# A change to a kernel

A Trainium2 kernel in raw Bass. Each change is traced through the code before it is run; then its result is given, and at the end why.

## The inputs

From the reference program:

~~~python
kernel_name = 'mk_decoder_postln_d4_seqx_r8_9e5bbc'
~~~

The reference program's inputs, by name, type and shape:

~~~text
x: float32 [4, 256, 256]
ctx_2048: float32 [4, 256, 256]
itok_BxS_13_99985: int32 [4, 256]
L0_attn_norm_scale: float32 [256]
L0_attn_split_scale: float32 [256]
L0_attn_Wq: float32 [256, 256]
L0_attn_Wk: float32 [128, 256]
L0_attn_Wv: float32 [128, 256]
L0_attn_Wo: float32 [256, 256]
L0_xattn_W_fc: float32 [256, 256]
L0_xattn_b_fc: float32 [256]
L0_xattn_W_q: float32 [256, 256]
L0_xattn_b_q: float32 [256]
L0_xattn_W_k: float32 [256, 256]
L0_xattn_b_k: float32 [256]
L0_xattn_W_v: float32 [256, 256, 1, 1]
L0_xattn_b_v: float32 [256]
L0_ffn_SU_ug: float32 [256]
L0_ffn_SU_dp: float32 [1024]
L0_ffn_Wscale_ug: float32 [2048]
L0_ffn_Wscale_dp: float32 [256]
L0_ffn_W_up: float32 [1024, 256]
L0_ffn_W_gate: float32 [1024, 256]
L0_ffn_W_down: float32 [256, 1024]
L1_attn_Wq: float32 [256, 256]
L1_attn_Wk: float32 [256, 256]
L1_attn_Wv: float32 [256, 256]
L1_attn_Wo: float32 [256, 256]
L1_xattn_Wh: float32 [2, 128, 128]
L1_xattn_wg_w: float32 [256, 256]
L1_xattn_wo_w: float32 [256, 256]
L1_xattn_gn_gamma: float32 [256]
L1_xattn_gn_beta: float32 [256]
L1_ffn_w1: float32 [1024, 256]
L1_ffn_b1: float32 [1024]
L1_ffn_w2: float32 [256, 1024]
L1_ffn_b2: float32 [256]
L2_attn_norm_w: float32 [256]
L2_attn_W_skip: float32 [256, 512]
L2_attn_W_in: float32 [256, 512]
L2_attn_conv_w: float32 [4, 1, 512]
L2_attn_conv_b: float32 [512]
L2_attn_W_delta_1: float32 [512, 128]
L2_attn_W_delta_2: float32 [128, 512]
L2_attn_b_delta_2: float32 [512]
L2_attn_W_B: float32 [512, 16]
L2_attn_W_C: float32 [512, 16]
L2_attn_A_log: float32 [512, 16]
L2_attn_W_D: float32 [512]
L2_attn_W_out: float32 [512, 256]
L2_xattn_Wq: float32 [256, 256]
L2_xattn_bq: float32 [256]
L2_xattn_Wkv: float32 [256, 512]
L2_xattn_bkv: float32 [512]
L2_xattn_Wp: float32 [256, 256]
L2_xattn_bp: float32 [256]
L2_ffn_gate_w: float32 [8, 256]
L2_ffn_w_up: float32 [704, 256]
L2_ffn_w_gate: float32 [704, 256]
L2_ffn_w_down: float32 [256, 704]
L2_ffn_up_A: float32 [8, 16, 256]
L2_ffn_up_B: float32 [8, 704, 16]
L2_ffn_gate_A: float32 [8, 16, 256]
L2_ffn_gate_B: float32 [8, 704, 16]
L2_ffn_down_A: float32 [8, 16, 704]
L2_ffn_down_B: float32 [8, 256, 16]
L3_attn_W_qkv: float32 [256, 768]
L3_attn_b_qkv: float32 [768]
L3_attn_W_out: float32 [256, 256]
L3_attn_b_out: float32 [256]
L3_ffn_gate_weight: float32 [64, 256]
L3_ffn_w_gate: float32 [64, 256, 96]
L3_ffn_w_up: float32 [64, 256, 96]
L3_ffn_w_down: float32 [64, 96, 256]
~~~

## The kernel

This version passes the check below. Parts that the changes do not touch are left out, as marked.

~~~python
from contextlib import ExitStack
import math
import numpy as np
import concourse.bass as bass
from concourse import mybir
from concourse.alu_op_type import AluOpType as ALU
ACT = mybir.ActivationFunctionType
F32 = mybir.dt.float32
BF16 = mybir.dt.bfloat16
I32 = mybir.dt.int32
AX = mybir.AxisListType
P = 128
B, S, D = 4, 256, 256
T = B * S
TILES = T // P
DC = D // P
HALF = 512
HALVES = T // HALF
# ... lines 19 to 24 left out
    chunks = -(-k // P)
# ... lines 26 to 83 left out
                "wbc": by_rows(np.tile(np.concatenate([a["L2_attn_W_B"], a["L2_attn_W_C"]], 1), (1, 3))),
# ... lines 85 to 130 left out
    def sem(self, name):
        if name not in self.sems:
            self.sems[name] = self.nc.alloc_semaphore(name)
            self.base[name] = 0
        return self.sems[name]
# ... lines 136 to 145 left out
    def link(self, eng, name, ins):
        s = self.sem(name)
        self.base[name] += 1
        ins.then_inc(s, 1)
        eng.wait_ge(s, self.base[name])
# ... lines 151 to 154 left out
def project(k, label, n, products, evacuate, on_sync=None, on_pool=None, on_dve=None, on_act=None,
            before=None):
# ... lines 157 to 159 left out
    filled, by_act, by_dve = k.sem("banks_filled"), k.sem("banks_emptied_by_act"), k.sem("banks_emptied_by_dve")
# ... lines 161 to 177 left out
        def _(act):
            if before is not None:
                before[1](act)
            for g in filter(by_scalar, range(n)):
                act.wait_ge(filled, f0 + g + 1)
                evacuate(g, k.bank(g % 8), nc.scalar, True).then_inc(by_act, 1)
            if on_act is not None:
                on_act(act)
        @block.vector
        def _(dve):
            if before is not None:
                before[2](dve)
            if on_dve is not None:
                on_dve(dve)
            for g in (g for g in range(n) if not by_scalar(g)):
                dve.wait_ge(filled, f0 + g + 1)
                evacuate(g, k.bank(g % 8), nc.vector, False).then_inc(by_dve, 1)
        if on_sync is not None:
            @block.sync
            def _(sp):
                on_sync(sp)
        if on_pool is not None:
            @block.gpsimd
            def _(pool):
                on_pool(pool)
# ... lines 203 to 205 left out
def copy(nc, on_act, out, in_):
    if on_act:
        return nc.scalar.activation(out, in_, ACT.Copy)
    return nc.vector.tensor_copy(out, in_)
def scaled(nc, on_act, out, in_, scale, bias=None):
    if on_act:
        return nc.scalar.activation(out, in_, ACT.Identity, bias=0.0 if bias is None else bias, scale=scale)
# ... lines 213 to 217 left out
        return nc.scalar.activation(out, in_, ACT.Identity, bias=bias)
# ... lines 219 to 221 left out
        return nc.scalar.activation(out, in_, ACT.Relu, bias=bias)
    return nc.vector.tensor_scalar(out, in_, bias, 0.0, ALU.add, ALU.max)
def features_out(w, xT, chunks=DC):
    def products(g, bank):
        m, half = divmod(g, HALVES)
        cols = slice(half * HALF, (half + 1) * HALF)
        return [(bank, w[:, c, m * P:(m + 1) * P], xT[:, c, cols], c == 0, c == chunks - 1, False)
                for c in range(chunks)]
    return products
def rows_out(w, xT, width, chunks=DC):
    def products(g, bank):
        return [(bank[:, :width], xT[:, c, g * P:(g + 1) * P], w[:, c, :], c == 0, c == chunks - 1, False)
                for c in range(chunks)]
    return products
def turned(k, src):
    def products(g, bank):
        c, half = divmod(g, HALVES)
        return [(bank[:, i * P:(i + 1) * P], src[:, half * 4 + i, c * P:(c + 1) * P], k.identity[:, :],
                 True, True, True) for i in range(4)]
    return products
def half_of(g):
    m, half = divmod(g, HALVES)
    return m, slice(half * HALF, (half + 1) * HALF)
def bias_into_residual(k, bias):
    for i in range(TILES):
        last = k.nc.gpsimd.tensor_tensor(k.X[:, i, :], k.X[:, i, :], bias, ALU.add)
    return last
def layernorm_in(k, label, products, times=1.0, out_scale=None, rows=None, eps=1e-5, turned_out=None,
                 follow=None):
# ... lines 251 to 333 left out
        def _(pool):
            for i in range(TILES):
                pool.wait_ge(var_ready, v0 + i + 1)
                nc.gpsimd.tensor_tensor(rstd[:, i:i + 1], var[:, i:i + 1], k.minus_half[:, :],
                                        ALU.pow).then_inc(rstd_ready, 1)
# ... lines 339 to 352 left out
            def _(sp):
                for i in range(TILES):
                    sp.wait_ge(norm_done, n0 + i + 1)
                    sp.dma_start(store[i], rows[:, i, :]).then_inc(k.sem("stored"), 16)
                sp.wait_ge(k.sem("stored"), 16 * TILES)
    for s in names:
        k.passed(s, TILES)
def attention(k, label, units, per_row, scores, values, ends, n_act=3, n_of=4, row_banks=1,
              chunks=lambda u: 2, turn_back=None):
# ... lines 362 to 365 left out
        k.sem(s) for s in names)
    s0, m0, e0, t0, pa0, pd0, v0, r0, rc0, rt0 = (k.at(s) for s in names)
    mx, probs, probsT = k.mx, k.probs, k.probsT
    on_act = lambda u: u % n_of == n_act
# ... lines 370 to 487 left out
def head_sums_divided(k, heads, hd, out, first=0, slot=None):
# ... lines 489 to 497 left out
        c, cols = half_of(g)
# ... lines 499 to 504 left out
        def _(act):
            for i in range(TILES // 2):
                last = nc.scalar.activation(dst[:, i, :], src[:, i, :], ACT.Square, accum_out=k.ssq[:, i:i + 1])
            last.then_inc(k.sem("half_squared"), 1)
            act.wait_ge(k.sem("factors_ready"), k.at("factors_ready") + 1)
            for i in range(TILES // 2):
                nc.scalar.activation(dst[:, i, :], src[:, i, :], ACT.Copy, scale=k.inv[:, i:i + 1])
# ... lines 512 to 524 left out
        def _(pool):
            pool.wait_ge(k.sem("power_base"), k.at("power_base") + 1)
            nc.gpsimd.tensor_tensor(k.powered[:, :], k.inv[:, :], k.powers[:, :], ALU.pow)\
                .then_inc(k.sem("power_done"), 1)
# ... lines 529 to 548 left out
        scale = k.sb(ctx, "l0_scale", [P, DC])
# ... lines 550 to 552 left out
            k.link(dve, "dve_step", nc.vector.tensor_tensor(scale[:, :], norm, split, ALU.mult))
            power(k, dve, nc.vector.tensor_scalar(k.inv[:, :], k.ssq[:, :], 1.0 / D, None, ALU.mult))
            k.link(dve, "dve_step", nc.vector.tensor_scalar(k.inv[:, :], k.powered[:, :], 1e-8, None, ALU.add))
# ... lines 556 to 590 left out
        def _(dve):
            steps(dve)
def swiglu(k, label, n, products, out, gate_scale=lambda g: 1.0, up_scale=lambda g: 1.0, first=None, mask=None,
# ... lines 594 to 598 left out
    with nc.Block(label) as block:
        @block.tensor
        def _(pe):
            for g in range(n):
                if g >= 4:
                    pe.wait_ge(gated_ready, d0 + g - 3)
                for out_, lhsT, rhs, start, stop in products(g, k.bank(2 * (g % 4)), k.bank(2 * (g % 4) + 1)):
                    last = nc.tensor.matmul(out_, lhsT, rhs, start=start, stop=stop, skip_group_check=True)
                last.then_inc(ready, 1)
        @block.scalar
        def _(act):
            for g in range(n):
                act.wait_ge(ready, g0 + g + 1)
                if g >= 4:
                    act.wait_ge(gated_ready, d0 + g - 3)
                nc.scalar.activation(k.gated[:, g % 4, :], k.bank(2 * (g % 4)), ACT.Silu,
                                     scale=gate_scale(g)).then_inc(silu_ready, 1)
        @block.vector
        def _(dve):
            if first is not None:
                first(dve)
            for g in range(n):
                dve.wait_ge(silu_ready, s0 + g + 1)
                nc.vector.scalar_tensor_tensor(out(g), k.bank(2 * (g % 4) + 1), up_scale(g), k.gated[:, g % 4, :],
                                               ALU.mult, ALU.mult).then_inc(gated_ready, 1)
                if mask is not None:
                    dve.wait_ge(gated_ready, d0 + g + 1)
                    nc.vector.tensor_tensor(out(g), out(g), mask(g), ALU.mult)
        if on_sync is not None:
            @block.sync
            def _(sp):
                on_sync(sp)
# ... lines 631 to 637 left out
        last = scaled(k.nc, on_act, out[:, parity, c, cols], bank, k.half_heads[:, parity:parity + 1],
                      bias[:, parity, c:c + 1])
    return last
def attention16(k, label, q, kk, v1, out, mask=None, bias=None, out_into_residual=False):
# ... lines 642 to 647 left out
        k.sem(s) for s in names)
    s0, m0, e0, t0, pa0, pd0, v0, r0, rc0, rt0 = (k.at(s) for s in names)
    on_act = lambda p: p % 2 == 1
    acts = lambda p: (p + 1) // 2
    chunks = lambda p: 1 if mask is not None and p // 8 % 2 == 0 else 2
# ... lines 653 to 666 left out
    with nc.Block(f"{label}_attention") as block:
        @block.tensor
        def _(pe):
            def score(i):
# ... lines 671 to 678 left out
                for parity in range(2):
                    for r in range(2):
                        at = 64 * (four % 2) + 32 * r
                        last = nc.tensor.matmul(score_bank(2 * i + r)[:, parity * S:parity * S + n],
                                         q[at:at + 32, parity, c, row * P:(row + 1) * P],
                                         kk[at:at + 32, c, b * S:b * S + n], start=mask is None, stop=True,
                                         skip_group_check=True)
                        if parity == 1:
                            last.then_inc(s_ready, 1)
            def turn(p):
# ... lines 689 to 731 left out
        def _(dve):
# ... lines 733 to 737 left out
            for p in range(pairs + 6):
# ... lines 739 to 749 left out
                if p >= 13 and p % 8 == 5:
# ... lines 751 to 754 left out
                    nc.vector.tensor_copy(turn_back[:, row % 2, :HALF], k.bank(row_bank(row))).then_inc(row_copied, 1)
# ... lines 756 to 759 left out
        def _(act):
            for p in range(pairs + 2):
# ... lines 762 to 770 left out
                if p >= 2 and on_act(p - 2):
# ... lines 772 to 774 left out
                    nc.scalar.activation(*turned_probs(p - 2), ACT.Copy).then_inc(by_act, 1)
        @block.gpsimd
        def _(pool):
            added_bias = bias_into_residual(k, bias)
            if out_into_residual:
                k.link(pool, "pool_step", added_bias)
                for row in range(TILES):
                    pool.wait_ge(row_done, r0 + row + 1)
                    nc.gpsimd.tensor_tensor(k.X[:, row, :], k.X[:, row, :], out[:, row, :], ALU.add)
# ... lines 784 to 825 left out
def l0_ffn(k, w):
    nc, inter = k.nc, 1024
    chunks = inter // P
    wug, wd, had = w("wug", DC), w("wd", chunks), w("had")
    su, sd, sc, sc_down = (w(n) for n in ("su", "sd", "sc", "sc_down"))
    with ExitStack() as ctx:
# ... lines 832 to 845 left out
        project(k, "l0f_hadamard_w", chunks // 2,
# ... lines 847 to 849 left out
                on_dve=steps)
# ... lines 851 to 863 left out
        project(k, "l0f_hadamard_x", 4,
                lambda g, bank: [(bank, had, ab[:, g // 2, half_of(g)[1]], True, True, False)],
                lambda g, bank, eng, on_act: scaled(nc, on_act, z[:, g // 2, half_of(g)[1]], bank, 1.0 / 16 / 64),
                on_dve=across)
# ... lines 868 to 918 left out
def l1_xattn(k, w):
# ... lines 920 to 923 left out
    with ExitStack() as ctx:
        qT, kT = k.sb(ctx, "l1x_qT", [P, heads, T]), k.sb(ctx, "l1x_kT", [P, heads, T])
        v, gate = k.sb(ctx, "l1x_v", [P, TILES, D]), k.sb(ctx, "l1x_gate", [P, DC, T])
# ... lines 927 to 956 left out
            k.link(dve, "dve_step", nc.vector.tensor_tensor(flat, flat, m, ALU.mult))
            k.link(dve, "dve_step", nc.vector.scalar_tensor_tensor(flat, flat, -1.0, flat, ALU.mult, ALU.max))
# ... lines 959 to 964 left out
        def with_gamma(i, bank):
            for c in range(DC):
                last = nc.scalar.activation(yT[:, c, i * P:(i + 1) * P], bank[:, c * P:(c + 1) * P], ACT.Identity,
                                            scale=gamma[:, c:c + 1], bias=beta[:, c:c + 1])
# ... lines 969 to 975 left out
def quantise_rows(k, label, src, width, weights_mean, qrows, alpha):
# ... lines 977 to 983 left out
    with nc.Block(label) as block:
        @block.scalar
        def _(act):
            for i in range(TILES):
                ins = nc.scalar.activation(k.squares[:, :width], src[:, i, :], ACT.Square, accum_out=k.ssq[:, i:i + 1])
                if i + 1 < TILES:
                    k.link(act, "act_step", ins)
            ins.then_inc(squared, 1)
            for i in filter(by_act, range(TILES)):
                act.wait_ge(added, d0 + i + 1)
                nc.scalar.activation(qrows[:, i, :], k.wide[:, i % 2, :width], ACT.Copy, bias=-ROUND).then_inc(taken, 1)
# ... lines 995 to 1002 left out
            k.link(dve, "dve_step", nc.vector.tensor_scalar(s[:, 1, :], k.powered[:, :], width ** -0.5, None, ALU.mult))
            k.link(dve, "dve_step", nc.vector.tensor_tensor(s[:, 2, :], s[:, 0, :], s[:, 1, :], ALU.mult))
            k.link(dve, "dve_step", nc.vector.tensor_scalar(s[:, 2, :], s[:, 2, :], 1e-5, None, ALU.max))
            k.link(dve, "dve_step", nc.vector.reciprocal(s[:, 3, :], s[:, 2, :]))
            k.link(dve, "dve_step", nc.vector.tensor_scalar(s[:, 3, :], s[:, 3, :], 127.0, None, ALU.mult))
            k.link(dve, "dve_step", nc.vector.tensor_tensor(s[:, 3, :], s[:, 3, :], s[:, 1, :], ALU.mult))
            k.link(dve, "dve_step", nc.vector.tensor_scalar(alpha[:, :], s[:, 2, :], weights_mean, 1.0 / 127,
                                                            ALU.mult, ALU.mult))
# ... lines 1011 to 1023 left out
        def _(pool):
            pool.wait_ge(k.sem("power_base"), k.at("power_base") + 1)
            nc.gpsimd.tensor_tensor(k.powered[:, :], k.inv[:, :], k.powers[:, :], ALU.pow)\
                .then_inc(k.sem("power_done"), 1)
# ... lines 1028 to 1033 left out
def l1_ffn(k, w):
    nc, inter = k.nc, 1024
    chunks = inter // P
    w1, w2, b1, b2 = w("w1", DC), w("w2", chunks), w("b1"), w("b2")
    with ExitStack() as ctx:
# ... lines 1039 to 1049 left out
            def _(act):
                nc.scalar.activation(sign1[:, :, :], w1, ACT.Sign)
                nc.scalar.activation(sign2[:, :, :], w2, ACT.Sign)
            @block.vector
            def _(dve):
                for n, wn in enumerate((w1, w2)):
                    nc.vector.tensor_reduce(sums[:, n:n + 1], wn, AX.XY, ALU.add, apply_absolute_value=True)
# ... lines 1057 to 1059 left out
        def turn(q, qT, n_chunks):
            def products(g, bank):
                half_bank = bank.bitcast(BF16)
                blocks = [(g * 8 + n) for n in range(8)]
                return [(half_bank[:, n * P:(n + 1) * P], q[:, blk % TILES, blk // TILES * P:(blk // TILES + 1) * P],
                         k.identity_bf[:, :], True, True, True) for n, blk in enumerate(blocks)]
# ... lines 1066 to 1069 left out
        def first(g, bank):
# ... lines 1071 to 1088 left out
def l3_attn(k, w):
# ... lines 1090 to 1092 left out
    with ExitStack() as ctx:
# ... lines 1094 to 1116 left out
        project(k, "l3_q", 4, features_out(wq, k.XT),
                lambda g, bank, eng, on_act: alternate_heads(k, on_act, qT, *half_of(g), bank, bq4), on_pool=v_bias)
        attention16(k, "l3", qT, kT, v1, o, mask, bias=bo)
        turn_rows(k, "l3_o_turned", o, oT)
        layernorm_in(k, "l3_out", rows_out(wo, oT, D))
def l3_xattn(k, w):
    nc, experts, per_expert = k.nc, 4, 12500 // 4
    with ExitStack() as ctx:
        k.gated = k.sb(ctx, "l3x_gated", [P, 4, HALF])
# ... lines 1126 to 1128 left out
        def choose(dve):
            dve.wait_ge(ids_loaded, 16)
            for e in range(experts):
                if e == 0:
                    ins = nc.vector.tensor_scalar(own[:, e, :], ids[:, :], float(per_expert), None, ALU.is_lt)
                else:
                    ins = nc.vector.tensor_scalar(own[:, e, :], ids[:, :], float(e * per_expert), None, ALU.is_ge)
                k.link(dve, "dve_step", ins)
            for e in range(1, experts - 1):
                k.link(dve, "dve_step", nc.vector.tensor_tensor(own[:, e, :], own[:, e, :], own[:, e + 1, :],
                                                                ALU.subtract))
            nc.vector.engine_nop().then_inc(k.sem("l3x_chosen"), 1)
        names = ("filled", "silu_ready", "gated_ready", "masked")
        filled, silu_ready, gated_ready, masked = (k.sem("l3x_" + n) for n in names)
        units = experts * DC * HALVES
        with nc.Block("l3x_up") as block:
            @block.tensor
            def _(pe):
                for g in range(units):
                    e, rest = divmod(g, 4)
                    m, cols = half_of(rest)
                    if g >= 8:
                        pe.wait_ge(gated_ready, g - 7)
                    for c in range(DC):
                        last = nc.tensor.matmul(k.bank(g % 8), k.ctxT[:, c, e * S + m * P:e * S + (m + 1) * P],
                                                k.XT[:, c, cols], start=c == 0, stop=c == DC - 1,
                                                skip_group_check=True)
                    last.then_inc(filled, 1)
            @block.scalar
            def _(act):
                for g in range(units):
                    act.wait_ge(filled, g + 1)
                    if g >= 4:
                        act.wait_ge(gated_ready, g - 3)
                    nc.scalar.activation(k.gated[:, g % 4, :], k.bank(g % 8), ACT.Silu).then_inc(silu_ready, 1)
            @block.vector
            def _(dve):
                choose(dve)
                for g in range(units):
                    e, rest = divmod(g, 4)
                    m, cols = half_of(rest)
                    dve.wait_ge(silu_ready, g + 1)
                    nc.vector.tensor_tensor(h[:, e, m, cols], k.bank(g % 8), k.gated[:, g % 4, :],
                                            ALU.mult).then_inc(gated_ready, 1)
            @block.gpsimd
            def _(pool):
                pool.wait_ge(k.sem("l3x_chosen"), 1)
                for g in range(units):
                    e, rest = divmod(g, 4)
                    m, cols = half_of(rest)
                    pool.wait_ge(gated_ready, g + 1)
                    nc.gpsimd.tensor_tensor(h[:, e, m, cols], h[:, e, m, cols], own[:, e, cols],
                                            ALU.mult).then_inc(masked, 1)
            @block.sync
            def _(sp):
                sp.dma_start(ids[:, :], k.token_ids).then_inc(ids_loaded, 16)
        def down(i, bank):
            return [(bank[:, :D], h[:, e, m, i * P:(i + 1) * P], k.ctxT[:, m, e * S:(e + 1) * S],
                     e == 0 and m == 0, e == experts - 1 and m == DC - 1, False)
                    for e in range(experts) for m in range(DC)]
        router = k.w_next("router", DC)
        def logits(j, bank):
            return [(bank[:, D:D + 64], k.XT[:, c, j * P:(j + 1) * P], router[:, c, :], c == 0, c == DC - 1)
                    for c in range(DC)]
        def logits_out(j, bank):
            return nc.scalar.activation(k.logits[:, j, :], bank[:, D:D + 64], ACT.Copy)
        layernorm_in(k, "l3x_out", down, follow=(k.next_loaded, logits, logits_out))
def l2_attn(k, w):
    nc, chunks, states = k.nc, 4, 16
    wsi, wd1, wout = w("wsi", DC), w("wd1", chunks), w("wout", chunks)
    wd2, wbc, conv, alog = w("wd2"), w("wbc", chunks), w("conv", chunks), w("alog", chunks)
    norm, conv_b, bd2, dskip, pick = (w(n) for n in ("norm", "conv_b", "bd2", "dskip", "pick"))
    with ExitStack() as ctx:
# ... lines 1202 to 1208 stand in the diff
        bc = k.sb(ctx, "l2_bc", [96, T])
        bc3 = k.sb(ctx, "l2_bc3", [96, T], BF16)
        pick_bf = k.sb(ctx, "l2_pick", [96, 32], BF16)
# ... lines 1212 to 1217 stand in the diff
            k.link(dve, "dve_step", nc.vector.memset(k.powers[:, :], -0.5))
            power(k, dve, nc.vector.tensor_scalar(k.inv[:, :], k.ssq[:, :], 1.0 / D, 1e-5, ALU.mult, ALU.add))
            k.link(dve, "dve_step", nc.vector.tensor_copy(k.inv[:, :], k.powered[:, :]))
        rms_rows(k, "l2_rms", k.X, xn, finish)
# ... lines 1222 to 1289 stand in the diff
        b_spread, c_spread, b_copied, c_copied, driven, decay_ready, scanned, by_dve, by_pool, summed, gated = (
            k.sem("l2_" + n) for n in names)
        padded = xpad[:, :, :, :].rearrange("p c b t -> p (c b t)")
        b_copy = padded[:, :2 * HALF].rearrange("p (n t) -> p n t", n=2)
        c_copy = padded[:, 2 * HALF:4 * HALF].rearrange("p (n t) -> p n t", n=2)
        steps = [(half, n) for half in range(HALVES) for n in range(states)]
        last_step, by_pool_chunk = len(steps) - 1, chunks - 1
        yT = flat(area[0])
        b_bank, c_bank, decay_bank, sum_bank = k.bank(0), k.bank(1), lambda c: k.bank(2 + c % 2), lambda c: k.bank(4 + c)
        with nc.Block("l2_scan") as block:
            @block.tensor
            def _(pe):
                def spread_b(i):
                    if i:
                        pe.wait_ge(b_copied, i)
                    half, n = steps[i]
                    nc.tensor.matmul(b_bank, pick_bf[:, n:n + 1].broadcast_to([96, P]),
                                     bc3[:, half * HALF:(half + 1) * HALF], start=True, stop=True).then_inc(b_spread, 1)
                def spread_c(i):
                    if i:
                        pe.wait_ge(c_copied, i)
                        pe.wait_ge(by_dve, 3 * i)
                    half, n = steps[i]
                    nc.tensor.matmul(c_bank, pick_bf[:, states + n:states + n + 1].broadcast_to([96, P]),
                                     bc3[:, half * HALF:(half + 1) * HALF], start=True, stop=True).then_inc(c_spread, 1)
                def sums(i, c):
# ... lines 1316 to 1322 left out
                    nc.tensor.matmul(sum_bank(c), k.identity[:, :], drive[:, (4 * i + c) % 8, :], start=n == 0,
                                     stop=n == states - 1, skip_group_check=True).then_inc(summed, 1)
# ... lines 1325 to 1339 left out
            def _(pool):
                def drives(i):
                    pool.wait_ge(b_copied, i + 1)
                    half = steps[i][0]
                    for c in range(chunks):
                        if i >= 2:
                            pool.wait_ge(summed, 4 * i - 7 + c)
                        nc.gpsimd.tensor_tensor(drive[:, (4 * i + c) % 8, :], dx[:, c, half * HALF:(half + 1) * HALF],
                                                b_copy[:, i % 2, :], ALU.mult).then_inc(driven, 1)
                drives(0)
                for i in range(len(steps)):
# ... lines 1351 to 1354 left out
                    nc.gpsimd.tensor_tensor(drive[:, (4 * i + by_pool_chunk) % 8, :], state[:, by_pool_chunk, :],
                                            c_copy[:, i % 2, :], ALU.mult).then_inc(by_pool, 1)
            @block.scalar
            def _(act):
                def copy_b(i):
# ... lines 1360 to 1362 left out
                    nc.scalar.activation(b_copy[:, i % 2, :], b_bank, ACT.Copy).then_inc(b_copied, 1)
                def copy_c(i):
# ... lines 1365 to 1367 left out
                    nc.scalar.activation(c_copy[:, i % 2, :], c_bank, ACT.Copy).then_inc(c_copied, 1)
                def decays(i, c):
# ... lines 1370 to 1372 left out
                    source = delta[:, c, half * HALF:(half + 1) * HALF].rearrange("p (b t) -> p b t", b=2)
                    nc.scalar.activation(decay_bank(c).rearrange("p (b t) -> p b t", b=2)[:, :, 1:], source[:, :, 1:],
                                         ACT.Exp, scale=a_neg[:, c, n:n + 1]).then_inc(decay_ready, 1)
# ... lines 1376 to 1387 left out
            def _(dve):
# ... lines 1389 to 1422 left out
                dve.wait_ge(gated, HALVES * chunks)
# ... lines 1424 to 1428 left out
def l2_xattn(k, w):
# ... lines 1430 to 1433 left out
    with ExitStack() as ctx:
# ... lines 1435 to 1459 left out
        on_act = lambda g: g < turns or g % 2 == 0
# ... lines 1461 to 1465 left out
        def wait_for_copied(eng, g):
            if on_act(g):
                eng.wait_ge(copied_by_act, acts(g))
            else:
                eng.wait_ge(copied_by_dve, g + 1 - acts(g))
        with nc.Block("l2x_prepare") as block:
            @block.tensor
            def _(pe):
                def rows_of(g, xT, w_):
# ... lines 1475 to 1477 left out
                    last.then_inc(filled, 1)
                def turn(g, i, rows, at):
# ... lines 1480 to 1485 left out
                for g in range(16, 20):
# ... lines 1487 to 1491 left out
                    last.then_inc(filled, 1)
                pe.wait_ge(k_split, 6)
                pe.wait_ge(pads_cleared, 2)
                for g in range(20, 28):
# ... lines 1496 to 1499 left out
                    last.then_inc(filled, 1)
                pe.wait_ge(q_rounded, 2)
                for g in range(28, 36):
# ... lines 1503 to 1506 left out
                    last.then_inc(filled, 1)
                pe.wait_ge(v_rounded, 1)
                for g in range(36, 38):
# ... lines 1510 to 1514 left out
                    last.then_inc(filled, 1)
            def evacuate(eng, g):
                eng.wait_ge(filled, g + 1)
# ... lines 1518 to 1530 left out
            def _(act):
                def split(n, half):
# ... lines 1533 to 1536 left out
                    nc.scalar.activation(k_part(n, half), of_tiles(kk, half), ACT.Copy).then_inc(k_split, 1)
# ... lines 1538 to 1554 left out
            def _(pool):
                for g in range(16):
                    pool.wait_ge(copied_by_act, g + 1)
                    rows = (kk if g < 8 else q)[:, g % 8, :]
                    nc.gpsimd.tensor_tensor(rows, rows, bk if g < 8 else bq, ALU.add).then_inc(biased, 1)
                pool.wait_ge(v_scale, 1)
                nc.gpsimd.tensor_tensor(vT[:, :, :], vT[:, :, :], v_inv[:, :].unsqueeze(2).broadcast_to([P, DC, T]),
                                        ALU.mult).then_inc(v_scaled, 1)
            @block.vector
            def _(dve):
                def scales(x, m, inv_, factor):
                    k.link(dve, "dve_step", nc.vector.tensor_reduce(m, x, AX.X, ALU.max, apply_absolute_value=True))
                    k.link(dve, "dve_step", nc.vector.tensor_scalar(m, m, factor / 127, 1e-8, ALU.mult, ALU.max))
                    ins = nc.vector.reciprocal(inv_, m)
                    if factor != 1.0:
                        k.link(dve, "dve_step", ins)
                        ins = nc.vector.tensor_scalar(inv_, inv_, factor, None, ALU.mult)
# ... lines 1572 to 1577 left out
                    k.link(dve, "dve_step", scales(x, of_groups(k_s, half), of_groups(inv, half), 1.0))
                    k.link(dve, "dve_step", nc.vector.tensor_tensor(x, x, spread(inv, half), ALU.mult))
                    k.link(dve, "dve_step", nc.vector.tensor_scalar(x, x, ROUND, -ROUND, ALU.add, ALU.add))
                    nc.vector.tensor_tensor(x, x, spread(k_s, half), ALU.mult).then_inc(k_scaled, 1)
                for n in range(2):
                    for half in range(2):
                        x = of_tiles(kk, half)
                        dve.wait_ge(k_split, 2 * n + half + 1)
                        nc.vector.tensor_tensor(x, x, k_part(n, half), ALU.subtract).then_inc(k_rest, 1)
# ... lines 1587 to 1589 left out
                    k.link(dve, "dve_step", scales(x, of_groups(q_s, half), of_groups(inv, half), hd ** -0.5))
                    k.link(dve, "dve_step", nc.vector.tensor_tensor(x, x, spread(inv, half), ALU.mult))
# ... lines 1592 to 1601 left out
        units, lag = TILES * heads, 7
# ... lines 1603 to 1609 left out
        def wait_for_landed(eng, u):
            eng.wait_ge(turned_into[u // 2 % 3], 16 * (u // 6 + 1))
        with nc.Block("l2x_attention") as block:
            @block.gpsimd
            def _(pool):
                bias_into_residual(k, bp)
# ... lines 1616 to 1678 left out
                        k.link(dve, "dve_step", nc.vector.reciprocal(k.recip[:, :], sums[:, tile % 2, :]))
# ... lines 1680 to 1684 left out
            def _(act):
                for i in range(units + 4):
                    if i < units:
                        tile, h = divmod(i, heads)
                        if by_dma(i):
                            act.wait_ge(max_taken, i + 1)
                            nc.scalar.activation(mx[:, i % 4, 1:2], mx[:, i % 4, 0:1], ACT.Copy, bias=LOG_255,
                                                 scale=q_s[:, i:i + 1]).then_inc(bias_by_act, 1)
# ... lines 1693 to 1702 left out
                    if i >= 3 and i - 3 < units and not by_dma(i - 3):
# ... lines 1704 to 1707 left out
                        nc.scalar.activation(pT_of(u), k.bank(6).bitcast(BF16)
                                             .rearrange("p (c t) -> p c t", c=TILES), ACT.Copy).then_inc(turned_copied, 1)
            @block.sync
            def _(sp):
                for u in range(1, units, 2):
                    sp.wait_ge(rounded, u + 1)
                    if u >= 6:
                        sp.wait_ge(added, u - 5)
                    sp.dma_start(pT_of(u), whole[:, u % 4, :], transpose=True).then_inc(turned_into[u // 2 % 3], 16)
# ... lines 1717 to 1720 left out
def l2_ffn(k, w):
    nc, experts, rank, hidden = k.nc, 8, 16, 704
    chunks = -(-hidden // P)
# ... lines 1724 to 1728 left out
    with ExitStack() as ctx:
# ... lines 1730 to 1757 left out
        units = HALVES * chunks
# ... lines 1759 to 1761 left out
        with nc.Block("l2f_experts") as block:
            @block.tensor
            def _(pe):
# ... lines 1765 to 1771 left out
                def base_products(u):
                    m, rows = u % chunks, rows_of[u % chunks]
                    for n, wb in enumerate((wu, wg)):
                        for c in range(DC):
                            last = nc.tensor.matmul(k.bank(first_pair(u) + n)[:rows, :], wb[:, c, m * P:m * P + rows],
                                                    k.XT[:, c, half_cols(u)], start=c == 0, stop=False,
                                                    skip_group_check=True)
                    last.then_inc(base_filled, 1)
                def lora_products(u, r, at):
                    m, rows = u % chunks, rows_of[u % chunks]
                    for n, wb in enumerate((ub, gb)):
                        last = nc.tensor.matmul(k.bank(at + n)[:rows, :], wb[:, m * P:m * P + rows],
                                                low_of[:, r, n, half_cols(u)], start=r == 1, stop=True,
                                                skip_group_check=True)
# ... lines 1786 to 1811 left out
                for h in range(2):
                    last = nc.tensor.matmul(k.bank(7)[:, h * 8:(h + 1) * 8], by_seq[:, h * P:(h + 1) * P],
                                            k.identity[:8, :8], start=True, stop=True, is_transpose=True,
                                            skip_group_check=True)
# ... lines 1816 to 1849 left out
            def _(dve):
# ... lines 1851 to 1859 left out
                k.link(dve, "dve_step", nc.vector.tensor_copy(index_f[:, :, :], index[:, :, :]))
# ... lines 1861 to 1869 left out
                nc.vector.tensor_reduce(mx[:, :], k.bank(6)[:8, :S], AX.X, ALU.max, negate=True).then_inc(seq_max, 1)
# ... lines 1871 to 1888 left out
                    k.link(dve, "dve_step", nc.vector.scalar_tensor_tensor(
                        down[:, cols], k.bank(7), 2.0, mask[:, 1, cols], ALU.mult, ALU.mult))
# ... lines 1891 to 1933 left out
            def _(pool):
                for u in range(units):
                    m, rows, ring = u % chunks, rows_of[u % chunks], u % 2
                    pool.wait_ge(first_weighed, u + 1)
                    pool.wait_ge(second_weighed, u + 1)
                    nc.gpsimd.tensor_tensor(mixed[:rows, m, half_cols(u)], ch[:rows, 0, ring, :],
                                            ch[:rows, 1, ring, :], ALU.add).then_inc(mixed_added, 1)
# ... lines 1941 to 1988 left out
    numbers, token_past, earlier = w("numbers"), w("token"), w("earlier")
# ... lines 1990 to 1994 left out
        p, top, tmp = sb("p", [P, TILES, experts]), sb("top", [P, TILES, 8]), sb("tmp", [P, chosen, experts])
# ... lines 1996 to 2002 left out
        block = sb("block", [P, TILES, chosen])
# ... lines 2004 to 2083 left out
            def _(act):
                act.wait_ge(max_ready, 1)
                for i in range(TILES):
                    nc.scalar.activation(p[:, i, :], k.logits[:, i, :], ACT.Exp, bias=mx[:, i:i + 1]).then_inc(exp_ready, 1)
                act.wait_ge(numbers_ready, 1)
                for i in range(TILES):
                    act.wait_ge(by_block, i + 1)
                    nc.scalar.activation(in_block[:, i, :, :], in_block[:, i, :, :], ACT.Copy,
                                         scale=token1[:, i:i + 1]).then_inc(scaled_ready, 1)
            @block_.gpsimd
            def _(pool):
                nc.gpsimd.memset(ones_bf[:, :], 1.0)
                nc.gpsimd.tensor_copy(earlier_bf[:, :], earlier).then_inc(ones_ready, 1)
                nc.gpsimd.tensor_copy(numbers16[:, :, :], numbers.unsqueeze(2).broadcast_to([P, P, chosen]))
                nc.gpsimd.tensor_scalar(token1[:, :], token, 1.0, None, ALU.add).then_inc(numbers_ready, 1)
            @block_.sync
            def _(sp):
                sp.dma_start(k.moe_rows.rearrange("(i p) d -> p i d", p=P), k.X[:, :, :]).then_inc(rows_stored, 16)
# ... lines 2102 to 2136 left out
            def _(pool):
                pool.wait_ge(rows_stored, 16)
                for b in range(blocks):
                    if b >= x_ring:
                        pool.wait_ge(x_turned, b - x_ring + 1)
                    nc.gpsimd.indirect_dma_start(
                        rows[:, b % x_ring, :], None, k.moe_rows,
                        bass.IndirectOffsetOnAxis(token_ids[:, b:b + 1], 0)).then_inc(gathered[b % x_ring], 16)
# ... lines 2145 to 2302 left out
            def _(sp):
                for i in range(TILES):
                    sp.wait_ge(normed, i + 1)
                    sp.dma_start(k.store[i], k.X[:, i, :]).then_inc(k.sem("stored"), 16)
                sp.wait_ge(k.sem("stored"), 16 * TILES)
# ... lines 2308 to 2316 left out
        k.psum = ctx.enter_context(nc.psum_tensor("psum", [P, 8, HALF], F32))
        k.bank = lambda i: k.psum[:, i, :]
# ... lines 2319 to 2340 left out
        first, later = k.sem("inputs_loaded"), k.sem("context_loaded")
        with nc.Block("start") as block:
            @block.sync
            def _(sp):
                sp.dma_start(k.X[:, :, :], x).then_inc(first, 16)
                sp.dma_start(k.consts[:, :], consts).then_inc(first, 16)
                load(sp, 0)
                sp.dma_start(k.ctxT[:, :, :], ctxT).then_inc(later, 16)
                sp.wait_ge(first, 32)
            @block.vector
            def _(dve):
                nc.vector.memset(k.minus_half[:, :], -0.5)
                nc.vector.memset(k.ones[:, :], 1.0)
                dve.wait_ge(first, 32)
                nc.vector.tensor_copy(k.identity_bf[:, :], k.identity[:, :])
# ... lines 2356 to 2358 left out
                def _(sp):
                    if n + 1 < len(STAGES):
                        load(sp, n + 1)
                    if stage in packs:
                        sp.wait_ge(loaded[n % 2], 16 * loads[n % 2])
                    if n == 1:
                        sp.wait_ge(later, 16)
# ... lines 2366 to 2380 left out
    cols = lambda v: v.reshape(T, D).T.reshape(DC, P, T).transpose(1, 0, 2)
# ... lines 2382 to 2394 left out
    ins = {name: nc.dram_tensor(name, v.shape, mybir.dt.from_np(v.dtype), kind="ExternalInput").ap()
           for name, v in arrays.items()}
# ... lines 2397 to 2402 left out
~~~

## The check

Each version is built for the chip and then run in the instruction-level simulator with its race detector on. The run must end, and the outputs must be finite and agree with the reference within bounds. A version can fail by a data race, a semaphore race, a deadlock, NaN or inf, wrong values, a read of memory that it has not written, or a refusal by the build. The simulator fills memory that was never written with NaN and refuses most reads of bytes that still belong to an earlier tile.

## Change 1, to the kernel above

~~~diff
--- before.py
+++ after.py
@@ -1202,7 +1202,6 @@
         area = [k.sb(ctx, f"l2_area{i}", [P, chunks * T]) for i in range(4)]
         xpad = k.sb(ctx, "l2_xpad", [P, chunks, B, 3 + S])
         xn = area[0][:, :TILES * D].rearrange("p (i d) -> p i d", d=D)
-        xnT = area[0][:, TILES * D:].rearrange("p (c t) -> p c t", t=T)
         flat = lambda t: t[:, :].rearrange("p (c t) -> p c t", t=T)
         delta, gate, x, tmp = (flat(a) for a in area)
         dx = tmp
@@ -1212,6 +1211,7 @@
         d1 = k.sb(ctx, "l2_d1", [P, T])
         a_neg = k.sb(ctx, "l2_a_neg", [P, chunks, states])
         drive, state = k.sb(ctx, "l2_drive", [P, 8, HALF]), k.sb(ctx, "l2_state", [P, chunks, HALF])
+        xnT = drive[:, :4, :].rearrange("p n t -> p (n t)").rearrange("p (c t) -> p c t", c=DC)
         def finish(dve):
             nc.vector.memset(xpad[:, :, :, 0:3], 0.0)
             nc.vector.tensor_copy(pick_bf[:, :], pick[0:96, :])
@@ -1222,68 +1222,119 @@
         project(k, "l2_turned", DC * HALVES, turned(k, xn),
                 lambda g, bank, eng, on_act: scaled(nc, on_act, xnT[:, g // 2, half_of(g)[1]], bank,
                                                     norm[:, g // 2:g // 2 + 1]))
-        into = lambda first: lambda g, bank: features_out(wsi, xnT)(g + HALVES * first, bank)
-        project(k, "l2_in", HALVES * chunks, into(chunks),
-                lambda g, bank, eng, on_act: copy(nc, on_act, xpad[:, g // 2, 2 * (g % 2):2 * (g % 2) + 2, 3:],
-                                                  bank.rearrange("p (b t) -> p b t", b=2)))
-        convolved = k.sem("l2_convolved")
-        def convolve(dve):
-            for c in range(chunks):
-                out = tmp[:, c, :].rearrange("p (b t) -> p b t", b=B)
-                k.link(dve, "dve_step", nc.vector.tensor_scalar(out, xpad[:, c, :, 0:S], conv[:, c, 0:1], None,
-                                                                ALU.mult))
-                for j in range(1, 4):
-                    ins = nc.vector.scalar_tensor_tensor(out, xpad[:, c, :, j:j + S], conv[:, c, j:j + 1], out,
-                                                         ALU.mult, ALU.add)
-                    if j < 3:
-                        k.link(dve, "dve_step", ins)
-                ins.then_inc(convolved, 1)
-        def activate(act):
-            for c in range(chunks):
-                act.wait_ge(convolved, c + 1)
-                nc.scalar.activation(x[:, c, :], tmp[:, c, :], ACT.Silu, bias=conv_b[:, c:c + 1])
-        project(k, "l2_skip", HALVES * chunks, into(0),
-                lambda g, bank, eng, on_act: nc.scalar.activation(gate[:, g // 2, half_of(g)[1]], bank, ACT.Silu),
-                on_dve=convolve, on_act=activate)
-        def small(g, bank):
-            cols = slice(g % 2 * HALF, (g % 2 + 1) * HALF)
-            if g < 2:
-                return [(bank, wd1[:, c, :], x[:, c, cols], c == 0, c == chunks - 1, False) for c in range(chunks)]
-            return [(bank[:96, :], wbc[:, c, :], x[:, c, cols], c == 0, c == chunks - 1, False)
-                    for c in range(chunks)]
-        def small_out(g, bank, eng, on_act):
-            cols = slice(g % 2 * HALF, (g % 2 + 1) * HALF)
-            return copy(nc, on_act, d1[:, cols], bank) if g < 2 else copy(nc, on_act, bc[:, cols], bank[:96, :])
-        project(k, "l2_delta1_bc", 4, small, small_out)
-        def split_bc(dve):
-            k.link(dve, "dve_step", nc.vector.tensor_copy(bc3[:, :], bc[:, :]))
-            k.link(dve, "dve_step", nc.vector.tensor_tensor(bc[:, :], bc[:, :], bc3[:, :], ALU.subtract))
-            nc.vector.tensor_copy(bc3[32:64, :], bc[32:64, :])
-            k.link(dve, "dve_step", nc.vector.tensor_copy(bc3[64:96, :], bc[64:96, :]))
-            k.link(dve, "dve_step", nc.vector.tensor_tensor(bc[64:96, :], bc[64:96, :], bc3[64:96, :], ALU.subtract))
-            nc.vector.tensor_copy(bc3[64:96, :], bc[64:96, :])
-        def z_out(g, bank, eng, on_act):
-            c, cols = half_of(g)
-            nc.scalar.activation(delta[:, c, cols], bank, ACT.Identity, bias=bd2[:, c:c + 1])
-            return nc.scalar.activation(tmp[:, c, cols], bank, ACT.Abs, bias=bd2[:, c:c + 1])
-        project(k, "l2_delta2", chunks * HALVES,
-                lambda g, bank: [(bank, wd2[:, g // 2 * P:(g // 2 + 1) * P], d1[:, half_of(g)[1]], True, True, False)],
-                z_out, on_dve=split_bc)
-        log_ready, act_step = k.sem("l2_log_ready"), "act_step"
-        with nc.Block("l2_softplus") as block:
+        units, early = HALVES * chunks, HALVES * chunks // 2
+        names = ("filled", "in_copied", "conv_step", "convolved", "x_ready", "gate_ready", "d1_copied", "bc_copied")
+        filled, in_copied, conv_step, convolved, x_ready, gate_ready, d1_copied, bc_copied = (
+            k.sem("l2_" + n) for n in names)
+        small_cols = lambda u: slice(u % 2 * HALF, (u % 2 + 1) * HALF)
+        def products(pe, g, bank):
+            for out, lhsT, rhs, start, stop, turn in features_out(wsi, xnT)(g, bank):
+                last = nc.tensor.matmul(out, lhsT, rhs, start=start, stop=stop, skip_group_check=True)
+            return last
+        def gate_out(g):
+            return nc.scalar.activation(gate[:, g // 2, half_of(g)[1]], k.bank(g % early), ACT.Silu)
+        with nc.Block("l2_in") as block:
+            @block.tensor
+            def _(pe):
+                for g in range(units):
+                    products(pe, units + g, k.bank(g)).then_inc(filled, 1)
+                for g in range(early):
+                    pe.wait_ge(in_copied, g + 1)
+                    products(pe, g, k.bank(g)).then_inc(filled, 1)
+                pe.wait_ge(in_copied, units)
+                for c in range(chunks):
+                    pe.wait_ge(x_ready, c + 1)
+                    for u in range(4):
+                        bank, weights = (k.bank(4 + u), wd1) if u < 2 else (k.bank(4 + u)[:96, :], wbc)
+                        last = nc.tensor.matmul(bank, weights[:, c, :], x[:, c, small_cols(u)], start=c == 0,
+                                                stop=c == chunks - 1, skip_group_check=True)
+                        if c == chunks - 1:
+                            last.then_inc(filled, 1)
             @block.scalar
             def _(act):
-                nc.scalar.activation(a_neg[:, :, :], alog, ACT.Exp)
-                k.link(act, act_step, nc.scalar.activation(tmp, tmp, ACT.Exp, scale=-1.0))
-                for c in range(chunks):
-                    nc.scalar.activation(tmp[:, c, :], tmp[:, c, :], ACT.Ln, bias=1.0).then_inc(log_ready, 1)
-                nc.scalar.activation(a_neg[:, :, :], a_neg[:, :, :], ACT.Copy, scale=-1.0)
+                def x_out(c):
+                    act.wait_ge(convolved, c + 1)
+                    nc.scalar.activation(x[:, c, :], tmp[:, c, :], ACT.Silu, bias=conv_b[:, c:c + 1]).then_inc(x_ready, 1)
+                def early_gate(g):
+                    act.wait_ge(filled, units + g + 1)
+                    gate_out(g).then_inc(gate_ready, 1)
+                for g in range(units):
+                    act.wait_ge(filled, g + 1)
+                    nc.scalar.activation(xpad[:, g // 2, 2 * (g % 2):2 * (g % 2) + 2, 3:],
+                                         k.bank(g).rearrange("p (b t) -> p b t", b=2), ACT.Copy).then_inc(in_copied, 1)
+                x_out(0)
+                x_out(1)
+                early_gate(0)
+                x_out(2)
+                early_gate(1)
+                early_gate(2)
+                x_out(3)
+                early_gate(3)
+                for u in range(2):
+                    act.wait_ge(filled, units + early + u + 1)
+                    nc.scalar.activation(d1[:, small_cols(u)], k.bank(4 + u), ACT.Copy).then_inc(d1_copied, 1)
             @block.vector
             def _(dve):
                 for c in range(chunks):
+                    out = tmp[:, c, :].rearrange("p (b t) -> p b t", b=B)
+                    dve.wait_ge(in_copied, 2 * c + 2)
+                    nc.vector.tensor_scalar(out, xpad[:, c, :, 0:S], conv[:, c, 0:1], None,
+                                            ALU.mult).then_inc(conv_step, 1)
+                    for j in range(1, 4):
+                        dve.wait_ge(conv_step, 3 * c + j)
+                        nc.vector.scalar_tensor_tensor(out, xpad[:, c, :, j:j + S], conv[:, c, j:j + 1], out, ALU.mult,
+                                                       ALU.add).then_inc(conv_step if j < 3 else convolved, 1)
+                for u in range(2, 4):
+                    dve.wait_ge(filled, units + early + u + 1)
+                    nc.vector.tensor_copy(bc[:, small_cols(u)], k.bank(4 + u)[:96, :]).then_inc(bc_copied, 1)
+        names = ("z_filled", "abs_taken", "delta_taken", "decay_exp", "exp_ready", "log_ready", "late_filled")
+        z_filled, abs_taken, delta_taken, decay_exp, exp_ready, log_ready, late_filled = (k.sem("l2_" + n) for n in names)
+        with nc.Block("l2_delta2") as block:
+            @block.tensor
+            def _(pe):
+                for g in range(units):
+                    nc.tensor.matmul(k.bank(g), wd2[:, g // 2 * P:(g // 2 + 1) * P], d1[:, half_of(g)[1]], start=True,
+                                     stop=True, skip_group_check=True).then_inc(z_filled, 1)
+                for g in range(early, units):
+                    pe.wait_ge(abs_taken, g - early + 1)
+                    pe.wait_ge(delta_taken, g - early + 1)
+                    products(pe, g, k.bank(g % early)).then_inc(late_filled, 1)
+            @block.scalar
+            def _(act):
+                nc.scalar.activation(a_neg[:, :, :], alog, ACT.Exp).then_inc(decay_exp, 1)
+                for c in range(chunks):
+                    for g in (2 * c, 2 * c + 1):
+                        act.wait_ge(z_filled, g + 1)
+                        nc.scalar.activation(tmp[:, c, half_of(g)[1]], k.bank(g), ACT.Abs,
+                                             bias=bd2[:, c:c + 1]).then_inc(abs_taken, 1)
+                    act.wait_ge(abs_taken, 2 * c + 2)
+                    nc.scalar.activation(tmp[:, c, :], tmp[:, c, :], ACT.Exp, scale=-1.0).then_inc(exp_ready, 1)
+                for c in range(chunks):
+                    act.wait_ge(exp_ready, c + 1)
+                    nc.scalar.activation(tmp[:, c, :], tmp[:, c, :], ACT.Ln, bias=1.0).then_inc(log_ready, 1)
+                act.wait_ge(decay_exp, 1)
+                nc.scalar.activation(a_neg[:, :, :], a_neg[:, :, :], ACT.Copy, scale=-1.0)
+                for g in range(early, units):
+                    act.wait_ge(late_filled, g - early + 1)
+                    gate_out(g)
+            @block.vector
+            def _(dve):
+                for g in range(units):
+                    dve.wait_ge(z_filled, g + 1)
+                    nc.vector.tensor_scalar(delta[:, g // 2, half_of(g)[1]], k.bank(g), bd2[:, g // 2:g // 2 + 1], None,
+                                            ALU.add).then_inc(delta_taken, 1)
+                step = lambda ins: k.link(dve, "dve_step", ins)
+                step(nc.vector.tensor_copy(bc3[:, :], bc[:, :]))
+                step(nc.vector.tensor_tensor(bc[:, :], bc[:, :], bc3[:, :], ALU.subtract))
+                nc.vector.tensor_copy(bc3[32:64, :], bc[32:64, :])
+                step(nc.vector.tensor_copy(bc3[64:96, :], bc[64:96, :]))
+                step(nc.vector.tensor_tensor(bc[64:96, :], bc[64:96, :], bc3[64:96, :], ALU.subtract))
+                nc.vector.tensor_copy(bc3[64:96, :], bc[64:96, :])
+                dve.wait_ge(delta_taken, units)
+                for c in range(chunks):
                     dve.wait_ge(log_ready, c + 1)
-                    k.link(dve, "dve_step", nc.vector.scalar_tensor_tensor(delta[:, c, :], delta[:, c, :], 0.0,
-                                                                           tmp[:, c, :], ALU.max, ALU.add))
+                    step(nc.vector.scalar_tensor_tensor(delta[:, c, :], delta[:, c, :], 0.0, tmp[:, c, :],
+                                                        ALU.max, ALU.add))
                     nc.vector.tensor_tensor(dx[:, c, :], delta[:, c, :], x[:, c, :], ALU.mult)
         names = ("b_spread", "c_spread", "b_copied", "c_copied", "driven", "decay_ready", "scanned",
                  "weighed_by_dve", "weighed_by_pool", "summed", "gated")
~~~

### Trace

1. The hunks in order.
- Hunk 1 drops `xnT` from the second half of `area[0]`.
- Hunk 2 makes `xnT` a view of `drive[:, :4, :]`.
- Hunk 3a replaces the projects `l2_in`, `l2_skip` and `l2_delta1_bc` with one block `l2_in`. It touches banks 0-7, `xpad`, `tmp`, `x`, `gate`, `d1`, `bc` and eight new semaphores.
- Hunk 3b replaces `l2_delta2` and `l2_softplus` with one block `l2_delta2`. It touches banks 0-7, `tmp`, `delta`, `a_neg`, `bc`, `bc3`, `dx`, late `gate` and seven new semaphores.

2. The `xnT` view. Four rows of 512 floats give 2048 per partition, and `c=DC` splits them into 2 x 1024, which is [P, 2, T]. `drive` is allocated on the line above, and no tensor grows. The project `l2_turned` writes every element through `xnT[:, g // 2, half_of(g)[1]]` for g = 0..3. The next writer of `drive` is the pool in `l2_scan`, a later block. The move also matters for `delta`, which is `area[0]`: late products still need `xnT` while `delta` is written, and the two no longer share bytes.

3. PE in `l2_in`, first loop. For g = 0, `products(pe, 8, bank(0))` takes m = 4, half 0; g = 7 takes index 15, m = 7, half 1. This is the old `into(chunks)` mapping, 8 + g. `features_out` yields six fields and six are unpacked. `filled` reaches 8.

4. Can an early gate product overwrite a bank still being read? For g = 0..3 PE waits `in_copied` g + 1, and ACT increments that on the copy out of bank g. The increment is attached to the reading instruction, so the read has completed. `filled` becomes 9..12, and `early_gate(g)` waits `units + g + 1`, which is 9..12. Closed.

5. The small products. PE waits `in_copied` 8, so banks 4-7 are free. For c = 0 it waits `x_ready` 1 and starts four separate banks; for c = 3 it waits 4, stops them, and increments `filled` to 13..16. Each bank carries one open group, so no `first_mm` clears another group's bits. ACT waits 13 and 14 for banks 4 and 5; DVE waits 15 and 16 for banks 6 and 7. The two engines are on different banks.

6. The convolution chain. For c = 0, DVE waits `in_copied` 2, so both halves are present. The first operation takes `conv_step` to 1; j = 1 waits 1, j = 2 waits 2, j = 3 waits 3 and increments `convolved`. For c = 3 the waits are 10, 11 and 12, with 9 increments from earlier chunks. Each in-place update of `tmp` follows a completed predecessor. The pad columns `xpad[..., 0:3]` are cleared in `finish`, in an earlier block.

7. Is there a cycle in `l2_in`? ACT performs eight copies depending only on `filled` 1..8. `x_out` depends on DVE, which depends on `in_copied`. The early gates depend on `filled` 9..12, which need only `in_copied` 1..4. PE then waits on `x_ready`, reached without any small product. ACT's last waits, 13 and 14, follow `x_out(3)`. No cycle.

8. Block ends. The removed `activate` wrote `x` with no increment, and a later project read it, so the printed passing code depends on ordering at the block end. `gate_ready`, `d1_copied` and `bc_copied` have no printed wait; their results are consumed in the next block. The implementation of `Block` is not printed.

9. PE in `l2_delta2`. z products g = 0..7 fill banks 0..7, `z_filled` 1..8. Late products g = 4..7 reuse banks 0..3 after `abs_taken` and `delta_taken` reach g - 3. Both readers of bank g - 4 have finished, since each engine increments on its read in order of g. The late gate reads wait `late_filled` 1..4. Closed.

10. ACT and DVE on the z banks. Formerly `z_out` issued both reads of a bank as `nc.scalar.activation`, one engine in sequence. Now ACT does `act.wait_ge(z_filled, g + 1)` and `nc.scalar.activation(tmp[...], k.bank(g), ACT.Abs, ...)`, while DVE does `dve.wait_ge(z_filled, g + 1)` and `nc.vector.tensor_scalar(delta[...], k.bank(g), ...)`. Is any wait placed between these two reads?

11. For g = 0, ACT first runs the small `a_neg` exponential, then waits `z_filled` 1 and reads bank 0. DVE waits the same value and reads bank 0 over the same 128 partitions. DVE never waits `abs_taken` in this loop, and ACT never waits `delta_taken` anywhere. For g = 1, both wait for 2 and read bank 1; for g = 7, both wait for 8 and read bank 7. PE alone joins the two semaphores, and only for later writes. Nothing orders any of the eight pairs.

12. Does it matter that both are reads? The Trainium skill's page "PSUM — Partial Sum Buffer" says two different engines in one bank and quadrant at once raise `PSUM_COLLISION`, and names a ScalarE read against a VectorE read; colliding readers mostly receive wrong data. The printed swiglu and `l3x_up` code orders DVE behind `silu_ready`, but that order is also needed for the data. Whether the detector counts two reads as a bank conflict is not printed. The scan's DVE reads are left out and cannot settle it.

13. The remaining softplus chain. ACT waits `abs_taken` 2c + 2 before `Exp`, `exp_ready` c + 1 before `Ln`, and `decay_exp` before negating `a_neg`. DVE waits `delta_taken` 8 and `log_ready` c + 1 before adding into `delta`; `step` then guards `dx`, which overwrites `tmp` only after that read. The `bc3` chain keeps its old links. Every new semaphore has increments from one engine only, so no wait can be met by a stray one.

14. Operands. `tensor_scalar` takes one PSUM input and a [P, 1] scalar, legal for VectorE. No GpSimd operand touches PSUM.

15. Weighing. The arithmetic, counts and memory moves close. The one open place is the unordered pair of reads of each z bank by ScalarE and VectorE, which exists for all eight banks. It is a bank conflict as the skill states it; the remaining doubt is whether the detector counts read against read. The forecast is a PSUM bank conflict reported as a data race in `l2_delta2`.

Verdict before the run: it fails with a data race (chance of passing: 37 in 100).

### Result

The version failed with a data race.

~~~text
PsumBankConflict: PSUM bank conflict (core 0): Activation READ(psum) and the earlier DVE READ(psum) both use PSUM bank 0, partitions 0-31, and nothing orders them: the earlier instruction is DVE instruction #692 and engine Activation is only synchronized with DVE instructions through #691.
Prior Instruction I-5588 : DVE TensorScalarPtr wait:S[l2_z_filled]>=1 out=[dt.float32@l2_area0_set:[[4096, 128], [1, 512]]] in=[dt.float32@psum_set:[[4096, 128], [1, 512]], dt.float32@arena0_set+3094:[[7320, 128], [1, 1]]] op0=AluOpType.add reverse0=False op1=AluOpType.bypass reverse1=False apply_transpose=False is_tensor_scalar_addr=False is_scalar_tensor_tensor=False is_tensor_tensor_scan=False negate_second_output=False  update:S[l2_delta_taken]++1
Current Instruction I-5544 : ACT Activation wait:S[l2_z_filled]>=1 out=[dt.float32@l2_area3_set:[[4096, 128], [1, 512]]] in=[dt.float32@psum_set:[[4096, 128], [1, 512]], dt.float32@arena0_set+3094:[[7320, 128], [1, 1]], 1, 0] func=ActivationFunctionType.Abs  update:S[l2_abs_taken]++1
~~~

## Trying a fix

Steps 10 and 11 found it: ACT's `Abs` (I-5544) and DVE's `tensor_scalar` (I-5588, #692) both wait only `l2_z_filled` >= 1 and read bank 0. One wait must order the engines per bank; DVE can take `abs_taken`, since ACT's loop never needs DVE.

~~~diff
--- before.py
+++ after.py
@@ -1321,5 +1321,5 @@
             def _(dve):
                 for g in range(units):
-                    dve.wait_ge(z_filled, g + 1)
+                    dve.wait_ge(abs_taken, g + 1)
                     nc.vector.tensor_scalar(delta[:, g // 2, half_of(g)[1]], k.bank(g), bd2[:, g // 2:g // 2 + 1], None,
                                             ALU.add).then_inc(delta_taken, 1)
~~~

`abs_taken` reaches g + 1 when ACT has finished reading bank g, which itself followed `z_filled` g + 1, so DVE's read is ordered behind both the matmul and ACT, as `swiglu` does through `silu_ready`. All eight `Abs` reads need only PE's first loop and ACT's own counts, so no cycle arises. PE's late waits stay valid. The remaining risk is a fault in left-out lines that the first report hid. Chance of passing: 88 in 100.

The patched version passed the check.

The pass confirms that one wait between the readers removes the conflict, and no second fault showed; the patched version was not run on a chip. It cures the fault for all eight banks. It gives up letting VectorE run ahead: its bank reads now follow ScalarE's `Abs`, and from g = 2 on also sit behind the `Exp` instructions queued between. PE's `pe.wait_ge(abs_taken, g - early + 1)` is now implied by its `delta_taken` wait, and may stay.

## Why change 1 failed

The rule is that of the Trainium skill's page "PSUM — Partial Sum Buffer": two engines may not access one bank and quadrant at once, reads against reads included. Before the change, `z_out` issued both reads as `nc.scalar.activation`, so one engine made them in sequence.

A run on a chip can go wrong as well: the page measured ScalarE-read with VectorE-read raising `PSUM_COLLISION`, mostly with wrong data, when they overlap. This kernel on a chip: not run.

The trace in hindsight. The verdict before the run was right. Steps 10 to 12 decided it and hold. The result settles the doubt of steps 12 and 15, "whether the detector counts read against read": it does. Step 1 miscounts: `l2_convolved` and `l2_log_ready` already stand in the removed code, so at most seven and six of the named semaphores are new, not eight and seven; nothing later rests on it. Step 8 is wrong for `gate_ready`: the next block, `l2_delta2`, writes the other half of `gate` and reads none of it, so only the results of `d1_copied` and `bc_copied` are consumed there. The verdict does not rest on that either. The pass of the patched version fits steps 9 and 13, whose counts it left as they were.

To carry over. When a change puts two accesses of one PSUM bank and quadrant on different engines, check that a wait or a chain of waits orders one behind the other. A shared wait on the producing matmul does not order two readers, and two unordered reads conflict as other accesses do.
